# Graph mixing, strided LSTM stack, two batch-normalised linear layers, residual layer norms

A Trainium2 kernel in raw Bass, and a series of changes to it. Each change is traced through the code, then its result is given.

The kernel handles the batch in `GROUPS` trips with two halves `h` in flight, each half with its own buffers and four PSUM banks. The first loop runs graph mixing, the LSTM steps (those with `p` in `SKIPS` on split half-precision weights and states), a residual layer norm, aggregation and the first linear layer into `z`. A second loop over chunks applies batch norm with Relu and the second linear layer through `bank[h][0]`, and a third loop applies the second batch norm, transposes, adds the kept `x1` and normalises. The PE multiplies, Scalar evacuates and activates, Vector does state updates and statistics, Pool computes reciprocal square roots and SP moves data. The engines are ordered against one another by counting semaphores; Pool adds one at the start to the semaphores in `free_at_start`, so that waits for a free buffer pass on the first trip.

## The inputs

The reference program's inputs, by name, type and shape:

~~~text
x: float32 [128, 128, 128]
adj: float32 [128, 128]
L0_gnn_Wg0: float32 [128, 128]
L0_gnn_bg0: float32 [128]
L0_gnn_Wg1: float32 [128, 128]
L0_gnn_bg1: float32 [128]
L0_gnn_Wih: float32 [4, 512, 128]
L0_gnn_Whh: float32 [4, 512, 128]
L0_gnn_bih: float32 [4, 512]
L0_gnn_bhh: float32 [4, 512]
L1_gnn_W1: float32 [256, 128]
L1_gnn_b1: float32 [256]
L1_gnn_g1: float32 [256]
L1_gnn_be1: float32 [256]
L1_gnn_W2: float32 [128, 256]
L1_gnn_b2: float32 [128]
L1_gnn_g2: float32 [128]
L1_gnn_be2: float32 [128]
~~~

## The kernel

This version passes the check below.

~~~python
from contextlib import ExitStack
import numpy as np
import concourse.bass as bass
from concourse import mybir
F32 = mybir.dt.float32
F16 = mybir.dt.float16
ALU = mybir.AluOpType
ACT = mybir.ActivationFunctionType
P = 128
BANK = 512
EPS = 1e-5
GB = 8
SKIPS = (2, 3, 4)
W_SCALE = 2.0 ** 6
H_SCALE = 2.0 ** 14
GATES_FIRST = ("i", "g", "o")
GATES_NEXT = ("i", "g", "f", "o")
GATE_AT = {"i": 0, "f": 1, "g": 2, "o": 3}
START = {"z_stored": 1, "z_stats": 1}
LSTM_JOBS = [("lstm", 1, c) for c in range(2)] + [("lstm", p, k) for p in SKIPS for k in range(p)]
JOBS = [("mix0",), ("lin0",), ("lin1",), ("mix1",)] + LSTM_JOBS + [("norm",), ("agg",), ("z1",)]
def gates_of(job):
    return GATES_FIRST if job[1] == 1 or job[2] == 0 else GATES_NEXT
def count_signals():
    total, at = {}, {}
    def signal(sem, key):
        total[sem] = total.get(sem, 0) + 1
        at[sem, key] = total[sem]
    for job in JOBS:
        kind = job[0]
        if kind == "lstm":
            for g in gates_of(job):
                signal("gates_full", (job, g))
                signal("gate_ready", (job, g))
            signal("tanh_cell", job)
            for what in ("input", "kept", "cell") if "f" in gates_of(job) else ("cell",):
                signal("cell_part", (job, what))
            for what in ("h", "high", "low"):
                signal("hidden", (job, what))
            continue
        for n in range(4 if kind == "z1" else 2):
            signal("product_full", (job, n))
        if kind in ("mix0", "lin0", "mix1", "agg"):
            for n in range(2):
                signal("evacuated", (job, n))
        if kind in ("lin0", "lin1"):
            for n in range(2):
                signal("biased", (job, n))
        if kind == "norm":
            for n in range(2):
                signal("residual", n)
            for n in range(1, 5):
                signal("moments", n)
            signal("rstd", 0)
            signal("normed", 0)
        if kind == "z1":
            for n in range(4):
                signal("z_stored", n)
            signal("z_stats", "bn")
            signal("z_stats", "kept")
    return total, at
def gnn_lstm_kernel(nc, x, adj, adjT, w0, b0_rep, w1, b1_rep, wih1, b_ih, b_hh, wr, gw1, gw2, vec1, vec2, out):
    NB = x.shape[0] * GB
    HALVES = x.shape[0]
    GROUPS = HALVES // 2
    HW = GB * P
    CHUNKS = HALVES * 2
    PER, AT = count_signals()
    x1_dram = nc.dram_tensor("x1_kept", [HALVES, P, HW], F32, kind="Internal").ap()
    with ExitStack() as ctx:
        def sb(name, shape, dt=F32):
            return ctx.enter_context(nc.sbuf_tensor(name, shape, dt))
        def sem(name):
            return ctx.enter_context(nc.semaphore(name))
        adj_sb = sb("adj_sb", [P, P])
        adjT_sb = sb("adjT_sb", [P, P])
        ahatT = sb("ahatT", [P, P])
        ident = sb("ident", [P, P])
        ident16 = sb("ident16", [P, P], F16)
        w0_sb = sb("w0_sb", [P, P])
        w1_sb = sb("w1_sb", [P, P])
        bias0 = sb("bias0", [P, P])
        bias1 = sb("bias1", [P, P])
        wih1_sb = sb("wih1_sb", [P, 3, P])
        w_hi = sb("w_hi", [P, len(SKIPS), 2, 4 * P], F16)
        w_lo = sb("w_lo", [P, len(SKIPS), 2, 4 * P], F16)
        lstm_bias = sb("lstm_bias", [P, 4, 4])
        bhh_sb = sb("bhh_sb", [P, 4, 4])
        gw1_sb = sb("gw1_sb", [P, 2, P])
        gw2_sb = sb("gw2_sb", [P, 2, P])
        v1_sb = sb("v1_sb", [P, 3, 2])
        v2_sb = sb("v2_sb", [P, 3])
        small = sb("small", [P, 16])
        neg_half = sb("neg_half", [P, GB])
        z = sb("z", [P, CHUNKS, 2, BANK])
        z_moments = sb("z_moments", [P, 2, CHUNKS, 6])
        def two(name, shape, dt=F32):
            return [sb(f"{name}{h}", shape, dt) for h in range(2)]
        xin = two("xin", [P, GB, P])
        buf1 = two("buf1", [P, 2, BANK])
        buf2 = two("buf2", [P, 2, BANK])
        h_hi = two("h_hi", [P, GB, P], F16)
        h_lo = two("h_lo", [P, GB, P], F16)
        s_hi = two("s_hi", [P, BANK], F16)
        s_lo = two("s_lo", [P, BANK], F16)
        gate_f = two("gate_f", [P, BANK])
        gate_o = two("gate_o", [P, BANK])
        cell = two("cell", [P, BANK])
        tcell = two("tcell", [P, BANK])
        bn = two("bn", [P, GB, 6])
        comb = two("comb", [P, 3, GB])
        mv = sb("mv", [P, 2, 2])
        veps = two("veps", [P, GB])
        rstd = two("rstd", [P, GB])
        zbn = two("zbn", [P, 2, 2, 6])
        gate_i = [buf1[h][:, 0, :] for h in range(2)]
        gate_g = [buf1[h][:, 1, :] for h in range(2)]
        acts = {"i": gate_i, "g": gate_g, "f": [t[:] for t in gate_f], "o": [t[:] for t in gate_o]}
        w_stage = z[:, 0:len(SKIPS), :, :]
        bank = [[ctx.enter_context(nc.psum_tensor(f"bank{h}{n}", [P, BANK], F32)) for n in range(4)]
                for h in range(2)]
        sem_loaded = sem("weights_loaded")
        sem_ident = sem("ident_ready")
        sem_setup = sem("setup_step")
        sem_degree = sem("degree_step")
        sem_setup_pe = sem("setup_product")
        sem_setup_pool = sem("setup_pow")
        sem_x = [sem(f"x_loaded{h}") for h in range(2)]
        sem_kept = [sem(f"x1_kept{h}") for h in range(2)]
        S = {name: [sem(f"{name}{h}") for h in range(2)] for name in PER}
        sem_bn1 = sem("bn1_step")
        sem_bn1_pow = sem("bn1_pow")
        r_ready = [sem(f"r_ready{h}") for h in range(2)]
        z2_full = [sem(f"z2_full{h}") for h in range(2)]
        z2_bn = [sem(f"z2_bn{h}") for h in range(2)]
        z2_kept = [sem(f"z2_kept{h}") for h in range(2)]
        sem_bn2 = sem("bn2_step")
        sem_bn2_pow = sem("bn2_pow")
        y_scaled = [sem(f"y_scaled{h}") for h in range(2)]
        z2_moments = [sem(f"z2_moments{h}") for h in range(2)]
        x1_back = [sem(f"x1_back{h}") for h in range(2)]
        y_full = [sem(f"y_full{h}") for h in range(2)]
        y_res = [sem(f"y_res{h}") for h in range(2)]
        y_mom = [sem(f"y_moments{h}") for h in range(2)]
        y_rstd = [sem(f"y_rstd{h}") for h in range(2)]
        y_norm = [sem(f"y_normed{h}") for h in range(2)]
        y_out = [sem(f"y_stored{h}") for h in range(2)]
        def wait(eng, name, h, g, key):
            eng.wait_ge(S[name][h], g * PER[name] + AT[name, key] + START.get(name, 0))
        def wait_last(eng, name, h, g):
            eng.wait_ge(S[name][h], g * PER[name] + START[name])
        free_at_start = [sem_kept, z2_bn, z2_kept, y_full, y_res, y_out] + [S[n] for n in START]
        def order():
            return [(h, job) for job in JOBS for h in range(2)]
        LOADS = 14
        block = ctx.enter_context(nc.Block())
        @block.sync
        def _(sp):
            for h in range(2):
                sp.dma_start(xin[h][:].rearrange("p b d -> p (b d)"), x[h]).then_inc(sem_x[h], 16)
            for dst, src in (
                (adjT_sb[:], adjT), (adj_sb[:], adj), (w0_sb[:], w0), (bias0[:], b0_rep), (w1_sb[:], w1),
                (bias1[:], b1_rep), (wih1_sb[:], wih1), (lstm_bias[:], b_ih), (bhh_sb[:], b_hh),
                (w_stage, wr), (gw1_sb[:], gw1), (gw2_sb[:], gw2), (v1_sb[:], vec1), (v2_sb[:], vec2),
            ):
                sp.dma_start(dst, src).then_inc(sem_loaded, 16)
            def keep_x1(h, g):
                wait(sp, "normed", h, g, 0)
                sp.dma_start(x1_dram[bass.ds(2 * g + h, 1)].rearrange("o p n -> p (o n)"),
                             buf2[h][:].rearrange("p a b -> p (a b)")).then_inc(sem_kept[h], 16)
            with sp.Fori(0, GROUPS - 1) as g:
                for h in range(2):
                    wait(sp, "residual", h, g, 1)
                    sp.dma_start(xin[h][:].rearrange("p b d -> p (b d)"),
                                 x[bass.ds(2 * g + 2 + h, 1)].rearrange("o p n -> p (o n)")).then_inc(sem_x[h], 16)
                for h in range(2):
                    keep_x1(h, g)
            for h in range(2):
                keep_x1(h, GROUPS - 1)
            for h in range(2):
                sp.wait_ge(sem_kept[h], 16 * GROUPS + 1)
            for h in range(2):
                sp.dma_start(xin[h][:].rearrange("p b d -> p (b d)"), x1_dram[h]).then_inc(x1_back[h], 16)
            def store(h, g):
                sp.wait_ge(y_norm[h], g + 1)
                sp.dma_start(out[bass.ds(2 * g + h, 1)].rearrange("o p n -> p (o n)"),
                             buf2[h][:].rearrange("p a b -> p (a b)")).then_inc(y_out[h], 16)
            with sp.Fori(0, GROUPS - 1) as g:
                for h in range(2):
                    sp.wait_ge(y_res[h], 2 * g + 3)
                    sp.dma_start(xin[h][:].rearrange("p b d -> p (b d)"),
                                 x1_dram[bass.ds(2 * g + 2 + h, 1)].rearrange("o p n -> p (o n)")
                                 ).then_inc(x1_back[h], 16)
                    store(h, g)
            for h in range(2):
                store(h, GROUPS - 1)
            for h in range(2):
                sp.wait_ge(y_out[h], 16 * GROUPS + 1)
        @block.gpsimd
        def _(pool):
            for pair in free_at_start:
                for s in pair:
                    pool.sem_inc(s, 1)
            nc.gpsimd.memset(ident[:], 0.0).then_inc(sem_ident, 1)
            nc.gpsimd.memset(neg_half[:], -0.5).then_inc(sem_ident, 1)
            pool.wait_ge(sem_ident, 2)
            nc.gpsimd.affine_select(out=ident[:], in_=ident[:], compare_op=ALU.not_equal, fill=1.0, base=0,
                                    pattern=[[-1, P]], channel_multiplier=1).then_inc(sem_ident, 1)
            pool.wait_ge(sem_setup, 2)
            nc.gpsimd.tensor_tensor(small[:, 3:4], small[:, 2:3], neg_half[:, 0:1], ALU.pow).then_inc(sem_setup_pool, 1)
            with pool.Fori(0, GROUPS) as g:
                for h in range(2):
                    wait(pool, "moments", h, g, 4)
                    nc.gpsimd.tensor_tensor(rstd[h][:], veps[h][:], neg_half[:], ALU.pow).then_inc(S["rstd"][h], 1)
            pool.wait_ge(sem_bn1, 2)
            nc.gpsimd.tensor_tensor(small[:, 6:8], small[:, 4:6], neg_half[:, 0:2], ALU.pow).then_inc(sem_bn1_pow, 1)
            pool.wait_ge(sem_bn2, 2)
            nc.gpsimd.tensor_tensor(small[:, 13:14], small[:, 12:13], neg_half[:, 0:1], ALU.pow).then_inc(sem_bn2_pow, 1)
            with pool.Fori(0, GROUPS) as g:
                for h in range(2):
                    pool.wait_ge(y_mom[h], 4 * g + 4)
                    nc.gpsimd.tensor_tensor(rstd[h][:], veps[h][:], neg_half[:], ALU.pow).then_inc(y_rstd[h], 1)
        def window(t, p, k):
            nw = P // p
            return t[:, :, k:k + p * (nw - 1) + 1:p]
        def lstm_bank(job, n):
            return (n + 3) % 4 if job == ("lstm", 1, 1) else n
        @block.tensor
        def _(pe):
            mm = nc.tensor.matmul
            pe.wait_ge(sem_loaded, 16 * LOADS)
            pe.wait_ge(sem_ident, 3)
            pe.wait_ge(sem_setup, 3)
            mm(bank[0][0][:, 0:P], bias0[:], adjT_sb[:], start=True, stop=True).then_inc(sem_setup_pe, 1)
            mm(bank[0][1][:, 0:P], adj_sb[:], buf2[0][:, 0, 0:P], start=True, stop=True).then_inc(sem_setup_pe, 1)
            pe.wait_ge(sem_setup, 6)
            def mix(h, job, g, banks, lhs, rhs, ready):
                for n in range(2):
                    ready(n)
                    for b in range(4 * n, 4 * n + 4):
                        last = mm(bank[h][banks[n]][:, (b % 4) * P:(b % 4 + 1) * P], lhs(b), rhs,
                                  start=True, stop=True)
                    last.then_inc(S["product_full"][h], 1)
            def emit(h, job, g):
                b1 = buf1[h][:].rearrange("p a (b n) -> p (a b) n", n=P)
                b2 = buf2[h][:].rearrange("p a (b n) -> p (a b) n", n=P)
                kind = job[0]
                if kind == "mix0":
                    pe.wait_ge(sem_x[h], 16 * g + 16)
                    wait_last(pe, "z_stored", h, g)
                    wait_last(pe, "z_stats", h, g)
                    mix(h, job, g, (0, 1), lambda b: xin[h][:, b, :], adjT_sb[:], lambda n: None)
                elif kind == "lin0":
                    for n in range(2):
                        wait(pe, "evacuated", h, g, (("mix0",), n))
                        mm(bank[h][2 + n][:], w0_sb[:], buf1[h][:, n, :], start=True, stop=True
                           ).then_inc(S["product_full"][h], 1)
                elif kind == "lin1":
                    mix(h, job, g, (0, 1), lambda b: b2[:, b, :], w1_sb[:],
                        lambda n: wait(pe, "evacuated", h, g, (("lin0",), n)))
                elif kind == "mix1":
                    mix(h, job, g, (2, 3), lambda b: b1[:, b, :], adjT_sb[:],
                        lambda n: wait(pe, "biased", h, g, (("lin1",), n)))
                elif kind == "lstm" and job[1] == 1:
                    c = job[2]
                    wait(pe, "evacuated", h, g, (("mix1",), c))
                    for n, gate in enumerate(GATES_FIRST):
                        if c == 1 and n > 0:
                            wait(pe, "gate_ready", h, g, (("lstm", 1, 0), GATES_FIRST[n - 1]))
                        mm(bank[h][lstm_bank(job, n)][:], wih1_sb[:, n, :], buf2[h][:, c, :], start=True, stop=True
                           ).then_inc(S["gates_full"][h], 1)
                elif kind == "lstm":
                    lstm_gates(h, job, g)
                elif kind == "norm":
                    wait(pe, "hidden", h, g, (LSTM_JOBS[-1], "low"))
                    for n in range(2):
                        for b in range(4 * n, 4 * n + 4):
                            to = bank[h][n][:, (b % 4) * P:(b % 4 + 1) * P]
                            mm(to, h_hi[h][:, b, :], ident16[:], start=True, stop=False)
                            last = mm(to, h_lo[h][:, b, :], ident16[:], start=False, stop=True)
                        last.then_inc(S["product_full"][h], 1)
                elif kind == "agg":
                    mix(h, job, g, (2, 3), lambda b: b2[:, b, :], ahatT[:],
                        lambda n: wait(pe, "normed", h, g, 0) if n == 0 else None)
                elif kind == "z1":
                    for c in range(2):
                        wait(pe, "evacuated", h, g, (("agg",), c))
                        for j in range(2):
                            mm(bank[h][2 * c + j][:], gw1_sb[:, j, :], buf1[h][:, c, :], start=True, stop=True
                               ).then_inc(S["product_full"][h], 1)
            def lstm_gates(h, job, g):
                _, p, k = job
                s, n_cols = p - SKIPS[0], GB * (P // p)
                prev = LSTM_JOBS[LSTM_JOBS.index(job) - 1]
                gates = gates_of(job)
                def part(gate, m, hi, lo, start, stop):
                    n = gates.index(gate)
                    to = bank[h][n][:, 0:n_cols].rearrange("p (b w) -> p b w", b=GB)
                    at = slice(GATE_AT[gate] * P, (GATE_AT[gate] + 1) * P)
                    mm(to, w_hi[:, s, m, at], hi, start=start, stop=False)
                    mm(to, w_hi[:, s, m, at], lo, start=False, stop=False)
                    return mm(to, w_lo[:, s, m, at], hi, start=False, stop=stop)
                xh, xl = window(h_hi[h], p, k), window(h_lo[h], p, k)
                if k == 0:
                    wait(pe, "hidden", h, g, (prev, "low"))
                    for gate in gates:
                        part(gate, 0, xh, xl, True, True).then_inc(S["gates_full"][h], 1)
                    return
                for gate in gates:
                    n = gates.index(gate)
                    if n < len(gates_of(prev)):
                        wait(pe, "gate_ready", h, g, (prev, gates_of(prev)[n]))
                    part(gate, 0, xh, xl, True, False)
                sh = s_hi[h][:, 0:n_cols].rearrange("p (b w) -> p b w", b=GB)
                sl = s_lo[h][:, 0:n_cols].rearrange("p (b w) -> p b w", b=GB)
                wait(pe, "hidden", h, g, (prev, "low"))
                for gate in gates:
                    part(gate, 1, sh, sl, False, True).then_inc(S["gates_full"][h], 1)
            with pe.Fori(0, GROUPS) as g:
                for h, job in order():
                    emit(h, job, g)
            with pe.Fori(0, CHUNKS // 2) as c:
                for h in range(2):
                    pe.wait_ge(z2_kept[h], c + 1)
                    pe.wait_ge(z2_bn[h], c + 1)
                    pe.wait_ge(r_ready[h], 2 * c + 2)
                    for j in range(2):
                        last = mm(bank[h][0][:], gw2_sb[:, j, :],
                                  z[:, bass.ds(2 * c + h, 1), j, :].rearrange("p o n -> p (o n)"),
                                  start=(j == 0), stop=(j == 1))
                    last.then_inc(z2_full[h], 1)
            with pe.Fori(0, GROUPS) as g:
                for h in range(2):
                    pe.wait_ge(y_res[h], 2 * g + 1)
                    for n in range(2):
                        pe.wait_ge(y_scaled[h], 2 * g + n + 1)
                        for b in range(4):
                            last = nc.tensor.transpose(bank[h][n][:, b * P:(b + 1) * P],
                                                       buf1[h][:, n, b * P:(b + 1) * P], ident[:])
                        last.then_inc(y_full[h], 1)
        @block.scalar
        def _(act):
            activation = nc.scalar.activation
            act.wait_ge(sem_setup, 6)
            def emit(h, job, g):
                kind = job[0]
                if kind in ("mix0", "agg"):
                    for n in range(2):
                        wait(act, "product_full", h, g, (job, n))
                        src = bank[h][n if kind == "mix0" else 2 + n]
                        activation(buf1[h][:, n, :], src[:], ACT.Copy).then_inc(S["evacuated"][h], 1)
                elif kind == "lin0":
                    for n in range(2):
                        wait(act, "biased", h, g, (job, n))
                        activation(buf2[h][:, n, :], buf2[h][:, n, :], ACT.Relu).then_inc(S["evacuated"][h], 1)
                elif kind == "mix1":
                    for n in range(2):
                        wait(act, "product_full", h, g, (job, n))
                        activation(buf2[h][:, n, :], bank[h][2 + n][:], ACT.Relu).then_inc(S["evacuated"][h], 1)
                elif kind == "lstm":
                    _, p, k = job
                    n_cols = BANK if p == 1 else GB * (P // p)
                    scale = 1.0 if p == 1 else 1.0 / (W_SCALE * H_SCALE)
                    for n, gate in enumerate(gates_of(job)):
                        wait(act, "gates_full", h, g, (job, gate))
                        if gate == "o" and job == ("lstm", 1, 1):
                            wait(act, "hidden", h, g, (("lstm", 1, 0), "h"))
                        activation(acts[gate][h][:, 0:n_cols], bank[h][lstm_bank(job, n)][:, 0:n_cols],
                                   ACT.Tanh if gate == "g" else ACT.Sigmoid,
                                   bias=lstm_bias[:, p - 1, GATE_AT[gate]:GATE_AT[gate] + 1],
                                   scale=scale).then_inc(S["gate_ready"][h], 1)
                    wait(act, "cell_part", h, g, (job, "cell"))
                    activation(tcell[h][:, 0:n_cols], cell[h][:, 0:n_cols], ACT.Tanh).then_inc(S["tanh_cell"][h], 1)
                elif kind == "z1":
                    for n in range(4):
                        c, j = n // 2, n % 2
                        wait(act, "product_full", h, g, (job, n))
                        activation(z[:, bass.ds(4 * g + 2 * h + c, 1), j, :].rearrange("p o n -> p (o n)"),
                                   bank[h][n][:], ACT.Identity, bias=v1_sb[:, 0, j:j + 1]
                                   ).then_inc(S["z_stored"][h], 1)
            with act.Fori(0, GROUPS) as g:
                for h, job in order():
                    emit(h, job, g)
            for h in range(2):
                wait_last(act, "z_stored", h, GROUPS)
            act.wait_ge(sem_bn1, 5)
            with act.Fori(0, CHUNKS // 2) as c:
                for h in range(2):
                    for j in range(2):
                        at = z[:, bass.ds(2 * c + h, 1), j, :].rearrange("p o n -> p (o n)")
                        activation(at, at, ACT.Relu, bias=small[:, 10 + j:11 + j], scale=small[:, 8 + j:9 + j]
                                   ).then_inc(r_ready[h], 1)
            act.wait_ge(sem_bn2, 5)
            with act.Fori(0, GROUPS) as g:
                for h in range(2):
                    act.wait_ge(y_full[h], 2 * g + 1)
                    for n in range(2):
                        activation(buf1[h][:, n, :],
                                   z[:, bass.ds(4 * g + 2 * h + n, 1), 0, :].rearrange("p o n -> p (o n)"),
                                   ACT.Identity, bias=small[:, 2:3], scale=small[:, 1:2]
                                   ).then_inc(y_scaled[h], 1)
        @block.vector
        def _(dve):
            ve = nc.vector
            dve.wait_ge(sem_loaded, 16 * LOADS)
            dve.wait_ge(sem_ident, 3)
            ve.tensor_copy(ident16[:], ident[:])
            ve.tensor_tensor(buf1[0][:, 0, 0:P], adj_sb[:], ident[:], ALU.mult)
            ve.tensor_tensor(buf1[0][:, 0, P:2 * P], adj_sb[:], adjT_sb[:], ALU.add)
            ve.tensor_tensor(adj_sb[:], adj_sb[:], ident[:], ALU.add).then_inc(sem_setup, 1)
            dve.wait_ge(sem_setup, 1)
            ve.tensor_tensor(buf1[0][:, 1, 0:P], buf1[0][:, 0, P:2 * P], buf1[0][:, 0, 0:P], ALU.subtract
                             ).then_inc(sem_degree, 1)
            dve.wait_ge(sem_degree, 1)
            ve.reduce_sum(small[:, 1:2], buf1[0][:, 1, 0:P], mybir.AxisListType.X).then_inc(sem_degree, 1)
            dve.wait_ge(sem_degree, 2)
            ve.tensor_scalar_add(small[:, 2:3], small[:, 1:2], 1.0).then_inc(sem_setup, 1)
            dve.wait_ge(sem_setup_pool, 1)
            ve.tensor_scalar(buf2[0][:, 0, 0:P], ident[:], small[:, 3:4], None, ALU.mult).then_inc(sem_setup, 1)
            ve.tensor_scalar(w_hi[:], w_stage, W_SCALE, None, ALU.mult).then_inc(sem_setup, 1)
            dve.wait_ge(sem_setup, 4)
            for s in range(3):
                for m in range(2):
                    ve.scalar_tensor_tensor(out=w_lo[:, s, m, :], in0=w_stage[:, s, m, :], scalar=W_SCALE,
                                            in1=w_hi[:, s, m, :], op0=ALU.mult, op1=ALU.subtract)
            ve.tensor_tensor(lstm_bias[:], lstm_bias[:], bhh_sb[:], ALU.add).then_inc(sem_setup, 1)
            dve.wait_ge(sem_setup_pe, 2)
            ve.tensor_copy(bias0[:], bank[0][0][:, 0:P])
            ve.tensor_scalar(ahatT[:], bank[0][1][:, 0:P], small[:, 3:4], None, ALU.mult).then_inc(sem_setup, 1)
            def over4(t):
                return t[:].unsqueeze(1).broadcast_to([P, 4, P])
            def emit(h, job, g):
                kind = job[0]
                b1 = buf1[h][:].rearrange("p a (b n) -> p (a b) n", n=P)
                b2 = buf2[h][:].rearrange("p a (b n) -> p (a b) n", n=P)
                if kind in ("lin0", "lin1"):
                    dst, base, bias = (b2, 2, bias0) if kind == "lin0" else (b1, 0, bias1)
                    if kind == "lin0":
                        dve.wait_ge(sem_kept[h], 16 * g + 1)
                    for n in range(2):
                        wait(dve, "product_full", h, g, (job, n))
                        ve.tensor_tensor(dst[:, 4 * n:4 * n + 4, :],
                                         bank[h][base + n][:].rearrange("p (b n) -> p b n", n=P),
                                         over4(bias), ALU.add).then_inc(S["biased"][h], 1)
                elif kind == "lstm":
                    lstm_state(h, job, g)
                elif kind == "norm":
                    for n in range(2):
                        wait(dve, "product_full", h, g, (job, n))
                        ve.scalar_tensor_tensor(out=buf1[h][:, n, :], in0=bank[h][n][:], scalar=1.0 / H_SCALE,
                                                in1=xin[h][:, 4 * n:4 * n + 4, :].rearrange("p b d -> p (b d)"),
                                                op0=ALU.mult, op1=ALU.add).then_inc(S["residual"][h], 1)
                    row_moments(h, buf1[h], lambda n: wait(dve, "residual", h, g, n), S["moments"][h],
                                lambda n: wait(dve, "moments", h, g, n))
                    wait(dve, "rstd", h, g, 0)
                    normalize(h, buf1[h], buf2[h], S["normed"][h])
                elif kind == "z1":
                    for n in range(4):
                        c, j = n // 2, n % 2
                        wait(dve, "z_stored", h, g, n)
                        last = ve.bn_stats(zbn[h][:, j, c, :], bank[h][n][:])
                    last.then_inc(S["z_stats"][h], 1)
                    wait(dve, "z_stats", h, g, "bn")
                    ve.tensor_copy(z_moments[:, :, bass.ds(4 * g + 2 * h, 2), :], zbn[h][:]
                                   ).then_inc(S["z_stats"][h], 1)
            def by_batch(t):
                return t[:].rearrange("p a (b n) -> p (a b) n", n=P)
            def row_moments(h, rows, wait_rows, moments, wait_moments):
                for b in range(GB):
                    if b % 4 == 0:
                        wait_rows(b // 4)
                    last = ve.bn_stats(bn[h][:, b, :], by_batch(rows)[:, b, :])
                last.then_inc(moments, 1)
                wait_moments(1)
                mean_e, m2_e, mean_o, m2_o = (bn[h][:, :, n] for n in (1, 2, 4, 5))
                apart, m2, mean = (comb[h][:, n, :] for n in range(3))
                ve.tensor_tensor(apart, mean_e, mean_o, ALU.subtract)
                ve.scalar_tensor_tensor(out=m2, in0=m2_e, scalar=P * EPS, in1=m2_o, op0=ALU.add, op1=ALU.add)
                ve.tensor_tensor(mean, mean_e, mean_o, ALU.add).then_inc(moments, 1)
                wait_moments(2)
                ve.tensor_scalar(mean, mean, 0.5, None, ALU.mult)
                ve.scalar_tensor_tensor(out=apart, in0=apart, scalar=0.25, in1=apart, op0=ALU.mult, op1=ALU.mult
                                        ).then_inc(moments, 1)
                wait_moments(3)
                ve.scalar_tensor_tensor(out=veps[h][:], in0=m2, scalar=1.0 / P, in1=apart, op0=ALU.mult,
                                        op1=ALU.add).then_inc(moments, 1)
            def normalize(h, rows, to, normed):
                for b in range(GB):
                    last = ve.tensor_scalar(by_batch(to)[:, b, :], by_batch(rows)[:, b, :], comb[h][:, 2, b:b + 1],
                                            rstd[h][:, b:b + 1], ALU.subtract, ALU.mult)
                last.then_inc(normed, 1)
            def lstm_state(h, job, g):
                _, p, k = job
                n_cols = BANK if p == 1 else GB * (P // p)
                i, gg, f, o = (acts[n][h][:, 0:n_cols] for n in ("i", "g", "f", "o"))
                c, tc = cell[h][:, 0:n_cols], tcell[h][:, 0:n_cols]
                part, hid = S["cell_part"][h], S["hidden"][h]
                wait(dve, "gate_ready", h, g, (job, "g"))
                if k == 0 or p == 1:
                    ve.tensor_tensor(c, i, gg, ALU.mult).then_inc(part, 1)
                else:
                    ve.tensor_tensor(i, i, gg, ALU.mult).then_inc(part, 1)
                    wait(dve, "gate_ready", h, g, (job, "f"))
                    ve.tensor_tensor(c, c, f, ALU.mult).then_inc(part, 1)
                    wait(dve, "cell_part", h, g, (job, "kept"))
                    ve.tensor_tensor(c, c, i, ALU.add).then_inc(part, 1)
                wait(dve, "tanh_cell", h, g, job)
                ve.scalar_tensor_tensor(out=f, in0=o, scalar=H_SCALE, in1=tc, op0=ALU.mult, op1=ALU.mult
                                        ).then_inc(hid, 1)
                if p == 1:
                    hi = h_hi[h][:, 4 * k:4 * k + 4, :].rearrange("p b t -> p (b t)")
                    lo = h_lo[h][:, 4 * k:4 * k + 4, :].rearrange("p b t -> p (b t)")
                    src = f
                elif k < p - 1:
                    hi, lo, src = s_hi[h][:, 0:n_cols], s_lo[h][:, 0:n_cols], f
                else:
                    hi, lo = window(h_hi[h], p, k), window(h_lo[h], p, k)
                    src = f.rearrange("p (b w) -> p b w", b=GB)
                wait(dve, "hidden", h, g, (job, "h"))
                ve.tensor_copy(hi, src).then_inc(hid, 1)
                wait(dve, "hidden", h, g, (job, "high"))
                ve.tensor_tensor(lo, src, hi, ALU.subtract).then_inc(hid, 1)
            with dve.Fori(0, GROUPS) as g:
                for h, job in order():
                    emit(h, job, g)
            for h in range(2):
                wait_last(dve, "z_stats", h, GROUPS)
            for j in range(2):
                last = ve.bn_aggr(mv[:, j, :], z_moments[:, j, :, :].rearrange("p c s -> p (c s)"))
            last.then_inc(sem_bn1, 1)
            dve.wait_ge(sem_bn1, 1)
            ve.tensor_tensor(small[:, 14:16], mv[:, 0:2, 0], v1_sb[:, 0, :], ALU.add)
            ve.tensor_scalar_add(small[:, 4:6], mv[:, 0:2, 1], EPS).then_inc(sem_bn1, 1)
            dve.wait_ge(sem_bn1_pow, 1)
            ve.tensor_tensor(small[:, 8:10], small[:, 6:8], v1_sb[:, 1, :], ALU.mult).then_inc(sem_bn1, 1)
            dve.wait_ge(sem_bn1, 3)
            ve.tensor_tensor(small[:, 14:16], small[:, 14:16], small[:, 8:10], ALU.mult).then_inc(sem_bn1, 1)
            dve.wait_ge(sem_bn1, 4)
            ve.tensor_tensor(small[:, 10:12], v1_sb[:, 2, :], small[:, 14:16], ALU.subtract).then_inc(sem_bn1, 1)
            with dve.Fori(0, CHUNKS // 2) as c:
                for h in range(2):
                    dve.wait_ge(z2_full[h], c + 1)
                    ve.bn_stats(zbn[h][:, 0, 0, :], bank[h][0][:]).then_inc(z2_bn[h], 1)
                    ve.tensor_scalar(z[:, bass.ds(2 * c + h, 1), 0, :].rearrange("p o n -> p (o n)"),
                                     bank[h][0][:], v2_sb[:, 0:1], None, ALU.add).then_inc(z2_kept[h], 1)
                    dve.wait_ge(z2_bn[h], c + 2)
                    ve.tensor_copy(z_moments[:, 0, bass.ds(2 * c + h, 1), :].rearrange("p o s -> p (o s)"),
                                   zbn[h][:, 0, 0, :]).then_inc(z2_moments[h], 1)
            for h in range(2):
                dve.wait_ge(z2_moments[h], CHUNKS // 2)
                dve.wait_ge(z2_kept[h], CHUNKS // 2 + 1)
            ve.bn_aggr(mv[:, 0, :], z_moments[:, 0, :, :].rearrange("p c s -> p (c s)")).then_inc(sem_bn2, 1)
            dve.wait_ge(sem_bn2, 1)
            ve.tensor_tensor(small[:, 14:15], mv[:, 0, 0:1], v2_sb[:, 0:1], ALU.add)
            ve.tensor_scalar_add(small[:, 12:13], mv[:, 0, 1:2], EPS).then_inc(sem_bn2, 1)
            dve.wait_ge(sem_bn2_pow, 1)
            ve.tensor_tensor(small[:, 1:2], small[:, 13:14], v2_sb[:, 1:2], ALU.mult).then_inc(sem_bn2, 1)
            dve.wait_ge(sem_bn2, 3)
            ve.tensor_tensor(small[:, 15:16], small[:, 14:15], small[:, 1:2], ALU.mult).then_inc(sem_bn2, 1)
            dve.wait_ge(sem_bn2, 4)
            ve.tensor_tensor(small[:, 2:3], v2_sb[:, 2:3], small[:, 15:16], ALU.subtract).then_inc(sem_bn2, 1)
            with dve.Fori(0, GROUPS) as g:
                for h in range(2):
                    dve.wait_ge(x1_back[h], 16 * g + 16)
                    dve.wait_ge(y_out[h], 16 * g + 1)
                    for n in range(2):
                        dve.wait_ge(y_full[h], 2 * g + n + 2)
                        ve.tensor_tensor(buf2[h][:, n, :], bank[h][n][:],
                                         xin[h][:, 4 * n:4 * n + 4, :].rearrange("p b d -> p (b d)"), ALU.add
                                         ).then_inc(y_res[h], 1)
                    row_moments(h, buf2[h], lambda n: dve.wait_ge(y_res[h], 2 * g + n + 2), y_mom[h],
                                lambda n: dve.wait_ge(y_mom[h], 4 * g + n))
                    dve.wait_ge(y_rstd[h], g + 1)
                    normalize(h, buf2[h], buf2[h], y_norm[h])
        return nc
INPUTS = ("x", "adj", "adjT", "w0", "b0_rep", "w1", "b1_rep", "wih1", "b_ih", "b_hh", "wr", "gw1", "gw2",
          "vec1", "vec2")
def kernel(**inputs):
    import concourse.bacc as bacc
    from concourse.bass_utils import run_bass_kernel_spmd
    a = {k: np.asarray(v) for k, v in inputs.items()}
    x = a["x"]
    nb = x.shape[0]
    wih, whh = a["L0_gnn_Wih"], a["L0_gnn_Whh"]
    laid = {
        "x": x.reshape(nb // GB, GB, P, P).transpose(0, 2, 1, 3).reshape(nb // GB, P, GB * P),
        "adj": a["adj"],
        "adjT": a["adj"].T,
        "w0": a["L0_gnn_Wg0"],
        "b0_rep": np.broadcast_to(a["L0_gnn_bg0"][None, :], (P, P)),
        "w1": a["L0_gnn_Wg1"],
        "b1_rep": np.broadcast_to(a["L0_gnn_bg1"][None, :], (P, P)),
        "wih1": np.stack([wih[0, GATE_AT[n] * P:(GATE_AT[n] + 1) * P].T for n in GATES_FIRST], axis=1),
        "b_ih": a["L0_gnn_bih"].reshape(4, 4, P).transpose(2, 0, 1),
        "b_hh": a["L0_gnn_bhh"].reshape(4, 4, P).transpose(2, 0, 1),
        "wr": np.stack([wih[1:], whh[1:]], axis=1).transpose(3, 0, 1, 2),
        "gw1": a["L1_gnn_W1"].reshape(2, P, P).transpose(2, 0, 1),
        "gw2": a["L1_gnn_W2"].reshape(P, 2, P).transpose(2, 1, 0),
        "vec1": np.stack([a[f"L1_gnn_{n}"].reshape(2, P).T for n in ("b1", "g1", "be1")], axis=1),
        "vec2": np.stack([a[f"L1_gnn_{n}"] for n in ("b2", "g2", "be2")], axis=1),
    }
    nc = bacc.Bacc("TRN2", target_bir_lowering=False, num_devices=1)
    arrays, args = {}, []
    for name in INPUTS:
        arrays[f"in_{name}"] = np.ascontiguousarray(laid[name])
        args.append(nc.dram_tensor(f"in_{name}", arrays[f"in_{name}"].shape, F32, kind="ExternalInput").ap())
    out = nc.dram_tensor("out", (nb // GB, P, GB * P), F32, kind="ExternalOutput").ap()
    gnn_lstm_kernel(nc, *args, out)
    result = run_bass_kernel_spmd(nc, [arrays], core_ids=[0]).results[0]["out"]
    return result.reshape(nb // GB, P, GB, P).transpose(0, 2, 1, 3).reshape(nb, P, P)
~~~

## The check

Each version is built for the chip and then run in the instruction-level simulator with its race detector on. The run must end, and the outputs must be finite and agree with the reference within bounds. A version can fail by a data race (a PSUM bank conflict among them), a semaphore race, a deadlock, NaN or inf, wrong values, a read of memory that it has not written, or a refusal by the build. The simulator fills memory that was never written with NaN and refuses most reads of bytes that still belong to an earlier tile.

## Change 1, to the kernel above

~~~diff
--- before.py
+++ after.py
@@ -321,8 +321,8 @@
                     emit(h, job, g)
             with pe.Fori(0, CHUNKS // 2) as c:
                 for h in range(2):
-                    pe.wait_ge(z2_kept[h], c + 1)
-                    pe.wait_ge(z2_bn[h], c + 1)
+                    pe.wait_ge(z2_kept[h], c)
+                    pe.wait_ge(z2_bn[h], c)
                     pe.wait_ge(r_ready[h], 2 * c + 2)
                     for j in range(2):
                         last = mm(bank[h][0][:], gw2_sb[:, j, :],
@@ -331,7 +331,7 @@
                     last.then_inc(z2_full[h], 1)
             with pe.Fori(0, GROUPS) as g:
                 for h in range(2):
-                    pe.wait_ge(y_res[h], 2 * g + 1)
+                    pe.wait_ge(y_res[h], 2 * g)
                     for n in range(2):
                         pe.wait_ge(y_scaled[h], 2 * g + n + 1)
                         for b in range(4):
@@ -436,7 +436,7 @@
                 if kind in ("lin0", "lin1"):
                     dst, base, bias = (b2, 2, bias0) if kind == "lin0" else (b1, 0, bias1)
                     if kind == "lin0":
-                        dve.wait_ge(sem_kept[h], 16 * g + 1)
+                        dve.wait_ge(sem_kept[h], 16 * g)
                     for n in range(2):
                         wait(dve, "product_full", h, g, (job, n))
                         ve.tensor_tensor(dst[:, 4 * n:4 * n + 4, :],
@@ -543,7 +543,7 @@
                     ve.bn_stats(zbn[h][:, 0, 0, :], bank[h][0][:]).then_inc(z2_bn[h], 1)
                     ve.tensor_scalar(z[:, bass.ds(2 * c + h, 1), 0, :].rearrange("p o n -> p (o n)"),
                                      bank[h][0][:], v2_sb[:, 0:1], None, ALU.add).then_inc(z2_kept[h], 1)
-                    dve.wait_ge(z2_bn[h], c + 2)
+                    dve.wait_ge(z2_bn[h], c + 1)
                     ve.tensor_copy(z_moments[:, 0, bass.ds(2 * c + h, 1), :].rearrange("p o s -> p (o s)"),
                                    zbn[h][:, 0, 0, :]).then_inc(z2_moments[h], 1)
             for h in range(2):
~~~

The change lowers by one the PE's waits on `z2_kept`, `z2_bn` and `y_res` and the Vector waits on `z2_bn` and `sem_kept`, keeping the initial increments. Two things are to be checked: whether each PE matmul into `bank[h][0]` follows the Vector engine's last reads of that bank, and whether the copy into `z_moments` follows the `bn_stats` that writes `zbn[h]` in the same iteration.

`z2_kept[h]` and `z2_bn[h]` hold Pool's 1 before Vector raises them. At `c` = 1 the PE waits for 1 on both, so its matmul may overwrite `bank[h][0]` before `bn_stats` and `tensor_scalar` of `c` = 0 have read it; `r_ready` comes from Scalar and does not order them. That is a fault.

At `c` = 0 Vector's wait on `z2_bn[h]` asks for 1, which Pool's increment already meets. It says nothing about the current `bn_stats`; only the intervening `tensor_scalar` stands before the copy.

Both places come after the whole group loop, and `dve.wait_ge(sem_kept[h], 16 * g)` stands inside it, so it is met first. At `g` = 1 it asks for 16, while the DMA in `keep_x1` takes the semaphore from 1 to 17. The Trainium skill's DMA page states that each engine posts its own +1 and only the full count means that all data landed. Fifteen engines reach 16 here. The wait can pass while the last engine still reads `buf2[h]`, which `lin0` then overwrites: a semaphore race.

Verdict: it fails with a semaphore race.

Result: the version failed with a semaphore race.

~~~text
SemaphoreRace: DVE (I-1558) waits for semaphore $108 x1_kept0 >= 16, which can be met part-way through SP (I-98) (incremented it to 17): on hardware the wait may pass before all of it has landed.
~~~

## Change 2, to the kernel above

~~~diff
--- before.py
+++ after.py
@@ -218,7 +218,7 @@
             nc.gpsimd.tensor_tensor(small[:, 13:14], small[:, 12:13], neg_half[:, 0:1], ALU.pow).then_inc(sem_bn2_pow, 1)
             with pool.Fori(0, GROUPS) as g:
                 for h in range(2):
-                    pool.wait_ge(y_mom[h], 4 * g + 4)
+                    pool.wait_ge(y_mom[h], 3 * g + 3)
                     nc.gpsimd.tensor_tensor(rstd[h][:], veps[h][:], neg_half[:], ALU.pow).then_inc(y_rstd[h], 1)
         def window(t, p, k):
             nw = P // p
@@ -321,8 +321,8 @@
                     emit(h, job, g)
             with pe.Fori(0, CHUNKS // 2) as c:
                 for h in range(2):
-                    pe.wait_ge(z2_kept[h], c + 1)
-                    pe.wait_ge(z2_bn[h], c + 1)
+                    pe.wait_ge(z2_kept[h], c)
+                    pe.wait_ge(z2_bn[h], c)
                     pe.wait_ge(r_ready[h], 2 * c + 2)
                     for j in range(2):
                         last = mm(bank[h][0][:], gw2_sb[:, j, :],
@@ -331,7 +331,7 @@
                     last.then_inc(z2_full[h], 1)
             with pe.Fori(0, GROUPS) as g:
                 for h in range(2):
-                    pe.wait_ge(y_res[h], 2 * g + 1)
+                    pe.wait_ge(y_res[h], 2 * g)
                     for n in range(2):
                         pe.wait_ge(y_scaled[h], 2 * g + n + 1)
                         for b in range(4):
~~~

The change makes Pool's last loop wait for `y_mom` at `3 * g + 3` and lowers by one the PE's waits on `z2_kept`, `z2_bn` and `y_res`. Two things are to be checked: whether Pool reads `veps[h]` only after the current group's `row_moments` has written it, and whether the PE writes `bank[h][0]` only after the Vector engine's reads of its earlier contents.

`row_moments` raises `y_mom[h]` four times per group, and the fourth increment belongs to the write of `veps[h]`. Pool's `3 * g + 3` asks for 3 at `g` = 0 and for 6 at `g` = 1, where the writes are numbers 4 and 8. Pool can read `veps[h]` too early, which is a fault. That loop lies behind `sem_bn2`, after the chunk loop, and the lowered `y_res` wait follows the PE's chunk loop, so the chunk loop is met first.

There `z2_kept[h]` and `z2_bn[h]` start at 1 from Pool's `sem_inc`. At `c` = 0 the PE waits for 0 and writes `bank[0][0]`. At `c` = 1 it waits for 1 on both, already present, and for `r_ready[0]` at 4, which Scalar supplies without waiting for Vector inside this loop. Its matmuls then write `bank[0][0]` again.

Vector's `bn_stats` of `c` = 0 waits only for `z2_full[0]` at 1, which the first pair of matmuls supplies. Nothing orders this read against the second pair. PE write and Vector read can meet in one bank, a data race.

Verdict: it fails with a data race.

Result: the version failed with a data race.

~~~text
PsumBankConflict: PSUM bank conflict (core 0): DVE READ(bank00) and the earlier PE WRITE(bank00) both use PSUM bank 0, partitions 0-31, and nothing orders them: the earlier instruction is PE instruction #3704 and engine DVE is only synchronized with PE instructions through #3700. Two engines may not access one 2048-byte PSUM bank within the same 32-partition quadrant at the same time, reads included and whether or not their bytes overlap (here partitions 0-127 on PE and 0-127 on DVE): the bank is one single-ported RAM per partition and the hardware does not arbitrate. On trn2 the NEFF runs to completion and NRT reports TRAINIUM_NC_ERROR_TYPE_PSUM_COLLISION (NRT_EXEC_COMPLETED_WITH_ERR, code 1004), a colliding read can return corrupted data and a colliding Activation or DVE write is mostly dropped; measured for every pairing of a PE write, an Activation read or write and a DVE read or write in one block, clean across quadrants and across banks. Order the two with a semaphore wait, or put them on different banks. (neuron-cc's scheduler fences such pairs, in a pass concourse does not run; Tile serializes the accesses to each PSUM bank.)
[cut]
~~~

## Change 3, to the kernel above

~~~diff
--- before.py
+++ after.py
@@ -548,7 +548,7 @@
                                    zbn[h][:, 0, 0, :]).then_inc(z2_moments[h], 1)
             for h in range(2):
                 dve.wait_ge(z2_moments[h], CHUNKS // 2)
-                dve.wait_ge(z2_kept[h], CHUNKS // 2 + 1)
+                dve.wait_ge(z2_kept[h], CHUNKS // 2)
             ve.bn_aggr(mv[:, 0, :], z_moments[:, 0, :, :].rearrange("p c s -> p (c s)")).then_inc(sem_bn2, 1)
             dve.wait_ge(sem_bn2, 1)
             ve.tensor_tensor(small[:, 14:15], mv[:, 0, 0:1], v2_sb[:, 0:1], ALU.add)
~~~

The change lowers by one the Vector engine's wait on `z2_kept` before the second `bn_aggr`, keeping the initial increment. Two things are to be checked: whether the last `tensor_scalar` write into `z` is complete before the Scalar engine reads that chunk in the final loop, and whether the last Vector read of `bank[h][0]` is complete before the PE transposes into it.

Pool's increment stays, so `z2_kept[h]` ends at `CHUNKS // 2 + 1`, and `CHUNKS // 2` leaves out the last `tensor_scalar` of each half. The line before it, `dve.wait_ge(z2_moments[h], CHUNKS // 2)`, counts a semaphore that Pool never raises, one per `tensor_copy`, so it requires the last copy of each half. That copy follows the same chunk's `tensor_scalar` in the Vector queue, which the Trainium skill's PSUM page calls strict FIFO. `bn_aggr` and the later steps then raise `sem_bn2` to 5, further Vector instructions behind the write. Scalar's `act.wait_ge(sem_bn2, 5)` precedes its final loop, so it reads a finished chunk.

The last Vector read of `bank[h][0]` before the transposes is made by that same `tensor_scalar`, after its `bn_stats`. The PE's `y_res[h]` at 1 is met by Pool alone, yet the transposes also wait for `y_scaled[h]` at 1. Scalar posts it only after `sem_bn2` has reached 5. The chain `z2_moments`, `sem_bn2`, `y_scaled` keeps the transposes behind the read.

Verdict: it passes the check.

Result: the version passed the check.
